# A change to a kernel

A Trainium2 kernel in raw Bass. Each change is traced through the code before it is run; then its result is given, and at the end why.

## The inputs

The reference program's inputs, by name, type and shape:

~~~text
x: float32 [64, 32, 512]
itok_B_0_15: int32 [64]
itok_Bx16_0_63: int32 [64, 16]
itok_B_207_1644: int32 [64]
itok_B_0_7: int32 [64]
L0_cond_weights: float32 [16, 32, 32]
L0_ffn_qweight: int32 [64, 512]
L0_ffn_qzeros: int32 [4, 64]
L0_ffn_scales: float16 [4, 512]
L0_ffn_bias: float16 [512]
L1_cond_Wq: float32 [4096, 512]
L1_cond_Wk: float32 [1024, 512]
L1_cond_Wv: float32 [1024, 512]
L1_cond_Wo: float32 [512, 4096]
L1_cond_q_norm_w: float32 [128]
L1_cond_k_norm_w: float32 [128]
L1_cond_k_cache: float32 [64, 32, 8, 128]
L1_cond_v_cache: float32 [64, 32, 8, 128]
L1_ffn_W_up: float32 [512, 512]
L1_ffn_gate_w: float32 [4, 512]
L1_ffn_expert_bias: float32 [4]
L1_ffn_lora_A: float32 [4, 8, 512]
L1_ffn_lora_B: float32 [4, 512, 8]
L2_cond_W: float32 [512, 512]
L2_cond_lora_A: float32 [16, 512, 16]
L2_cond_lora_B: float32 [16, 16, 512]
L2_ffn_w1q: float32 [1376, 128]
L2_ffn_a1: float32 [2, 512]
L2_ffn_b1: float32 [1376, 2]
L2_ffn_w3q: float32 [1376, 128]
L2_ffn_a3: float32 [2, 512]
L2_ffn_b3: float32 [1376, 2]
L2_ffn_w2q: float32 [512, 344]
L2_ffn_a2: float32 [2, 1376]
L2_ffn_b2: float32 [512, 2]
L3_cond_W: float32 [512, 512]
L3_cond_Wr: float32 [8, 512]
L3_cond_A: float32 [8, 16, 512]
L3_cond_B: float32 [8, 512, 16]
L3_ffn_qweight_t: int8 [512, 512]
L3_ffn_wscale: float32 [512]
L3_ffn_bias: float32 [512]
~~~

## The kernel

This version passes the check below. Parts that the changes do not touch are left out, as marked.

~~~python
from contextlib import ExitStack
import numpy as np
import concourse.bass as bass
from concourse import mybir
F32 = mybir.dt.float32
BF16 = mybir.dt.bfloat16
F16 = mybir.dt.float16
I32 = mybir.dt.int32
U32 = mybir.dt.uint32
ALU = mybir.AluOpType
ACT = mybir.ActivationFunctionType
AX = mybir.AxisListType
P = 128
B, S, HID = 64, 32, 512
KC = HID // P
GB = P // S
GROUPS = B // GB
D = 128
# ... lines 19 to 22 left out
HT = HQH + HKH
# ... lines 24 to 35 left out
NQT = HT * D // 512
STEPS, STEPS1, RSTEPS = 17, 8, 8
TURNS = D // S
def blocks_turned(r, b):
    return NQT + TURNS * GB * (r - 1) + TURNS * (b + 1)
class Shared:
    def __init__(self, sb, sem):
# ... lines 43 to 46 left out
        self.xT = sb("xT", [P, KC, P], F32)
# ... lines 48 to 52 left out
        self.mhalf = sb("mhalf", [P, HT], F32)
        self.rot = sb("rot", [P, HT, D], F32)
        self.tmp = sb("tmp", [P, 3 * HT // 5, D // 2], F32)
        self.csn = sb("csn", [P, 2, D // 2], F32)
        self.w4 = sb("w4", [P, 4, D], F32)
        self.qkT = sb("qkT", [P, GB, HT, S], F32)
        self.dma_bt, self.bt_bounded, self.rows_ready, self.half_made = (sem(n) for n in ("dma_bt", "bt_bounded", "rows_ready", "half_made"))
        self.projected, self.raw_copied, self.squared, self.summed = (sem(n) for n in ("projected", "raw_copied", "squared", "summed"))
        self.rstd_step, self.rope_step, self.q_turned, self.q_copied = (sem(n) for n in ("rstd_step", "rope_step", "q_turned", "q_copied"))
        self.tab_made, self.placed = sem("tab_made"), sem("placed")
        self.out_xT = [sem(f"a_out_xT{i}") for i in range(2)]
        self.out_fold = sem("a_out_fold")
        self.passed = sem("passed")
        self.dma_k = [sem(f"dma_k{i}") for i in range(2)]
        self.dma_v = [sem(f"dma_v{i}") for i in range(2)]
ROPE_PARTS = [[(0, 12, 0)], [(12, HQH - 12, 0), (HQH, HKH, 2)]]
def make_tables(e, W, cosine, sine):
    for i, t in enumerate((cosine, sine)):
        part = lambda v: v[:, :, :].rearrange("p (s b) (h n) -> p s b h n", b=2, h=2)[:, :, i, :, :]
        e.tensor_tensor(part(W.tab), t.unsqueeze(1).unsqueeze(1).broadcast_to([P, 2, 2, D // 2]), part(W.w4), ALU.mult).then_inc(W.tab_made, 1)
def rotate(e, W, r, i, gathers=None):
    H2 = D // 2
    raw, rot, tmp, tab, ss, rstd, mhalf, rope_step, rstd_step = W.raw, W.rot, W.tmp, W.tab, W.ss, W.rstd, W.mhalf, W.rope_step, W.rstd_step
# ... lines 76 to 78 left out
    for t0, t1 in ((0, 1), (1, 2), (2, 3)) if i == 0 else ((3, NQT),):
        a, b = 4 * t0, 4 * t1
        e.wait_ge(W.summed, NQT * r + t1)
        e.sem_inc(W.passed, 1)
        e.tensor_scalar(ss[:, a:b], ss[:, a:b], 1.0 / D, EPS, ALU.mult, ALU.add).then_inc(rstd_step, 1)
        e.wait_ge(rstd_step, powers + 1)
        e.tensor_tensor(rstd[:, a:b], ss[:, a:b], mhalf[:, a:b], ALU.pow).then_inc(rstd_step, 1)
# ... lines 86 to 88 left out
        e.tensor_tensor(raw[:, a:b, :], raw[:, a:b, :], rstd[:, a:b].unsqueeze(2).broadcast_to([P, b - a, D]), ALU.mult).then_inc(rope_step, 1)
        done = done + 1
    e.wait_ge(rope_step, done)
    if i == 0:
        e.wait_ge(W.tab_made, 2 * (r + 1))
        if not (isinstance(r, int) and r == 0):
            e.wait_ge(W.q_turned, blocks_turned(r - 1, GB - 1) if not (isinstance(r, int) and r == 1) else NQT)
    for a, m, t in ROPE_PARTS[i]:
        e.tensor_tensor(rot[:, a:a + m, :], raw[:, a:a + m, :], tab[:, t, :].unsqueeze(1).broadcast_to([P, m, D]), ALU.mult).then_inc(rope_step, 1)
    done = done + len(ROPE_PARTS[i])
    for half, (to, of) in enumerate(((0, H2), (H2, 0))):
# ... lines 100 to 103 left out
        for a, m, t in ROPE_PARTS[i]:
            e.tensor_tensor(tmp[:, a - h0:a - h0 + m, :], raw[:, a:a + m, of:of + H2],
                            tab[:, t + 1, to:to + H2].unsqueeze(1).broadcast_to([P, m, H2]), ALU.mult).then_inc(rope_step, 1)
        done = done + len(ROPE_PARTS[i])
        e.wait_ge(rope_step, done)
        e.tensor_tensor(rot[:, h0:h1, to:to + H2], rot[:, h0:h1, to:to + H2], tmp[:, 0:n, :], ALU.add).then_inc(rope_step, 1)
        done = done + 1
    e.wait_ge(rope_step, done)
def attention(nc, sb, pb, sem, wqkv, wo, o_last, dma_wqkv, dma_wo, x1T_d, tab_d, y_d, A, ident, iota, seqf, v_rows, load_beside, W):
    k_sb, v_sb, bt, v_row, xT, tab = W.k_sb, W.v_sb, W.bt, W.v_row, W.xT, W.tab
# ... lines 114 to 123 left out
    p_last = sb("p_last", [P, 2, HKH, S], F32)
    pT = sb("pT", [P, 2, LC, P], F32)
# ... lines 126 to 131 stand in the diff
    ps_oT = pb("ps_oT", [P, HKH, P], F32)
    ps_t = [pb(f"ps_t{i}", [P, 512], F32) for i in range(2)]
# ... lines 134 to 149 left out
    def wait(e, s, n):
        if not isinstance(n, int) or n > 0:
            e.wait_ge(s, n)
# ... lines 153 to 157 left out
    def pairs(e, body):
# ... lines 159 to 165 left out
        with e.Fori(GROUPS // 2 + 1, GROUPS - 1) as k:
            for i in range(2):
                body(2 * k + i, i)
        body(ROUNDS - 2, 0)
        body(ROUNDS - 1, 1)
    is_ = lambda r, n: isinstance(r, int) and r == n
    last = lambda r: is_(r, ROUNDS - 1)
    first = lambda r: is_(r, 0)
    def ahead(r, u, n):
        if u + n < UNITS:
            return r, u + n
        return None if last(r) else (r + 1, u + n - UNITS)
    with nc.Block() as block:
        @block.sync
        def _(e):
            def load_new(r, a):
                wait(e, weighed, UNITS * (r - 1) + HKH * (a + 1))
# ... lines 183 to 186 left out
            def body(r, half, g):
                for b in range(GB):
# ... lines 189 to 197 left out
                    wait(e, scored, UNITS * r + HKH * (b - 1))
# ... lines 199 to 204 left out
                    if b == 1 and not first(r) and not is_(r, 1):
                        e.wait_ge(y_copied, r - 1)
                        e.dma_start(y_d[bass.ds(r - 2, 1), :, :].rearrange("a p n -> (a p) n"), y_sb[:, :]).then_inc(dma_y, 16)
            body(0, 0, 0)
            e.wait_ge(W.out_fold, 32)
            for i in range(2):
                e.wait_ge(W.out_xT[i], 16 * (GROUPS // 2))
            body(1, 0, 1)
            with e.Fori(2, GROUPS) as g:
                body(g, 0, g)
            with e.Fori(0, GROUPS - 1) as g:
                body(g + GROUPS, 1, g)
# ... lines 217 to 221 left out
        def _(e):
            def load_w(half):
                for t in range(NT):
                    at = slice(512 * t, 512 * t + 512)
                    e.dma_start(wqkv[:, :, at], A["wqkv_w"][half][:, :, at]).then_inc(dma_wqkv, 16)
            def load_x(g, stored, r):
                for s, n in zip(W.out_xT, stored):
                    e.wait_ge(s, 16 * n)
                e.wait_ge(W.tab_made, 2 * r)
                e.dma_start(xT[:, :, :], x1T_d[bass.ds(g, 1), :, :, :].rearrange("a p k n -> (a p) k n")).then_inc(dma_x, 16)
                e.dma_start(csn[:, :, :], tab_d[bass.ds(g, 1), :, :, :].rearrange("a p k n -> (a p) k n")).then_inc(dma_tab, 16)
            def load_rows(r):
                for i in range(2):
# ... lines 235 to 237 left out
            def load_v(r, b):
                wait(e, weighed, UNITS * r + HKH * (b - 1))
# ... lines 240 to 243 left out
            def body(r, xg=None, weights=False):
# ... lines 245 to 248 left out
                rotate(e, W, r + 1, 0, lambda: load_v(r, 2))
                rotate(e, W, r + 1, 1)
                load_v(r, 3)
                e.wait_ge(raw_copied, NT * (r + 2))
                if xg is not None:
                    load_x(xg, (GROUPS // 2, GROUPS // 2), r + 2)
                if weights:
                    load_w(1)
                load_rows(r + 1)
                load_v(r + 1, 0)
                load_v(r + 1, 1)
            load_x(1, (1, 1), 1)
            e.memset(v_new[:, :, :], 0.0).then_inc(v_cleared, 1)
            e.wait_ge(W.out_fold, 32)
            e.dma_start(wo[:, :, :], A["wo_w"][0]).then_inc(dma_wo, 16)
            body(0, 2)
# ... lines 265 to 278 left out
        def _(e):
            def project(r, t, k0, k1):
                if k0 == 0:
                    if t == 0:
                        e.wait_ge(dma_x, 16 * r)
                        e.wait_ge(summed, NQT * r)
                    if t == 1:
                        wait(e, y_copied, r - 2)
                    if is_(r, GROUPS) and t == 0:
                        e.wait_ge(dma_wqkv, 16 * NT)
                    if t >= 2:
                        e.wait_ge(summed, NQT * r + t - 1)
# ... lines 291 to 294 left out
            def out_product(r, i, h0, h1):
                if h0 == 0:
# ... lines 297 to 299 left out
                    wait(e, y_copied, r)
# ... lines 301 to 305 left out
            def score(r, u, i):
                b, h = divmod(u, HKH)
                n = UNITS * r + u
                if h == 0:
                    if first(r):
                        e.wait_ge(q_copied, NQT)
# ... lines 312 to 315 left out
                wait(e, normed, 2 * (n - 1))
                wait(e, p_copied_v, GB * r + (u - 1) // HKH)
# ... lines 318 to 320 left out
            def turn_p(r, u):
# ... lines 322 to 324 left out
                wait(e, p_copied_a, n)
# ... lines 326 to 331 left out
            def weigh(r, u):
                b, h = divmod(u, HKH)
                n = UNITS * r + u
                if h == 0:
                    e.wait_ge(dma_v[b % 2], 16 * LC * (2 * r + b // 2 + 1))
                    wait(e, o_copied, GB * r + b)
# ... lines 338 to 367 left out
        def _(e):
            def raw_copy(r, t):
                e.wait_ge(projected, NT * r + t + 1)
                if t == 0:
                    wait(e, rope_step, STEPS * r)
                if t < NQT:
                    e.activation(raw[:, 4 * t:4 * t + 4, :], ps_t[bank_of(t)][:, :].rearrange("p (h d) -> p h d", h=4), ACT.Copy).then_inc(raw_copied, 1)
                    e.wait_ge(raw_copied, NT * r + t + 1)
                    e.activation(ps_t[bank_of(t)][:, :], ps_t[bank_of(t)][:, :], ACT.Square).then_inc(squared, 1)
                else:
                    for a in range(GB):
                        wait(e, dma_vn[a], 16 * HKH * r)
                    e.activation(v_raw[:, :], ps_t[bank_of(t)][:, :], ACT.Copy).then_inc(raw_copied, 1)
# ... lines 381 to 385 left out
            def copy_pT(r, u):
                n = UNITS * r + u
                e.wait_ge(p_turned, n + 1)
                wait(e, weighed, n - 1)
                e.activation(pT[:, u % 2, :, :], ps_pT[:, :].rearrange("p (c n) -> p c n", c=LC), ACT.Copy).then_inc(p_copied_a, 1)
            def copy_oT(r, b, i):
                e.wait_ge(weighed, UNITS * r + HKH * (b + 1))
                if b == 0:
                    wait(e, wo_done, r - 1)
                to = o_last if last(r) else oT[:, i, :, :]
                e.activation(to[:, :, S * b:S * b + S], ps_oT[:, :, :].rearrange("p a (h s) -> p (a h) s", h=REP), ACT.Copy).then_inc(o_copied, 1)
            def copy_y(r):
                e.wait_ge(wo_done, r + 1)
                wait(e, dma_y, 16 * r)
                e.activation(y_sb[:, :], ps_t[0][:, :], ACT.Copy).then_inc(y_copied, 1)
            def place(r, b):
                if first(r):
                    e.wait_ge(q_copied, NQT)
                else:
                    e.wait_ge(q_turned, blocks_turned(r, b))
                wait(e, scored, UNITS * r + HKH * (b - 1))
                e.activation(k_sb[:, b % 2, NPP, :, :], qkT[:, b, HQH:HT, :], ACT.Copy).then_inc(placed, 1)
            def body(r, i):
                for u in range(UNITS):
# ... lines 410 to 421 left out
                    if ahead(r, u, 2) is not None:
# ... lines 423 to 428 stand in the diff
            pairs(e, body)
            copy_oT(ROUNDS - 1, GB - 1, 1)
        @block.vector
        def _(e):
            def sums(r, t):
                e.wait_ge(squared, NQT * r + t + 1)
                if t == 0:
                    wait(e, rstd_step, RSTEPS * r)
                e.tensor_reduce(ss[:, 4 * t:4 * t + 4], ps_t[bank_of(t)][:, :].rearrange("p (h d) -> p h d", h=4), AX.X, ALU.add).then_inc(summed, 1)
            def make_mask(r, b):
                e.tensor_scalar(mask[:, b % 2, :], iota[:, :], seqf[:, bass.ds(GB * r + b, 1)], NEG, ALU.is_ge, ALU.mult).then_inc(mask_made, 1)
# ... lines 440 to 445 left out
            def mask_scores(r, u):
# ... lines 447 to 452 left out
                e.tensor_tensor_reduce(out=scores(u), in0=scores(u), in1=mask[:, b % 2, :], scale=-SCALE, scalar=3e38,
                                       op0=ALU.add, op1=ALU.min, accum_out=nmax[:, u % 2:u % 2 + 1]).then_inc(masked, 1)
            def norm(r, u):
# ... lines 456 to 460 left out
                wait(e, p_turned, n - 1)
                e.tensor_scalar(p_sb[:, u % 2, :], scores(u)[:, 0:L], rinv[:, u % 2:u % 2 + 1], None, ALU.mult).then_inc(normed, 1)
                wait(e, p_turned, UNITS * r + HKH * (b - 1))
                e.tensor_scalar(p_last[:, b % 2, h, :], scores(u)[:, L:KEYS], rinv[:, u % 2:u % 2 + 1], None, ALU.mult).then_inc(normed, 1)
            def copy_pT(r, u):
# ... lines 466 to 468 left out
                wait(e, weighed, UNITS * r + HKH * (b - 1))
# ... lines 470 to 474 left out
            def turn(r, m):
                b, j = divmod(m, TURNS)
                rows, at = slice(S * b, S * b + S), slice(S * j, S * j + S)
                if m == 0:
                    e.wait_ge(rope_step, STEPS * (r + 1))
                if j == 0:
                    e.wait_ge(scored, UNITS * (r - 1) + HKH * (b + 1))
                    e.wait_ge(placed, GB * (r - 1) + b + 1)
                e.transpose(qkT[at, b, :, :], rot[rows, :, at]).then_inc(q_turned, 1)
# ... lines 484 to 512 left out
MAGIC = 12582912.0
PI = float(np.pi)
C1, C2 = 6.28125, 0.0019350051879882812
C3 = 2 * PI - C1 - C2
COND_C, STATES = 32, 16
NIB = 8
XB = 4
FOLD = [("w2", (KC, HID)), ("w2t", (KC, HID)), ("b2", (2, HID)), ("b2t", (KC, 2 * P)), ("a13", (KC, P)), ("w2f", (KC, 2 * P)), ("b2f", (2, 2 * P))]
FOLDED = 2 * P
def embed(nc, sb, pb, sem, wqkv, wo, dma_wqkv, A, x1T_d, tab_d, ident, iota, dma_const, seqf, v_rows, W):
# ... lines 523 to 526 left out
    HD = D // 2
    NW, NA = KC * HID, GROUPS * HD
# ... lines 529 to 531 left out
    diff = v_room[:, 0:NW // 2].bitcast(F16).rearrange("p (k n) -> p k n", k=KC)
    sc = v_room[:, NW // 2:NW].bitcast(F16).rearrange("p (k n) -> p k n", k=KC)
    ang = v_room[:, NW:NW + NA].rearrange("p (g n) -> p g n", g=GROUPS)
    kk = v_room[:, NW + NA:NW + 2 * NA].rearrange("p (g n) -> p g n", g=GROUPS)
    cs_sn = rot_room[:, 0:2 * NA].rearrange("p (k g n) -> p k g n", k=2, g=GROUPS)
    sn = rot_room[:, NA:2 * NA].rearrange("p (g n) -> p g n", g=GROUPS)
    cs = rot_room[:, 0:NA].rearrange("p (g n) -> p g n", g=GROUPS)
    packed = W.tmp[:, :, :].rearrange("p m n -> p (m n)")[:, 0:GROUPS * S].rearrange("p (g s) -> p g s", g=GROUPS)
    NB = HALVES * B * LC
    btx = raw_room[:, 0:NB].bitcast(I32).rearrange("p (h n) -> p h n", h=HALVES)
# ... lines 542 to 548 stand in the diff
    posi = sb("posi", [P, GROUPS], I32)
# ... lines 550 to 582 stand in the diff
    PAGES_AT = {3: (0, 0), 4: (0, 1), 5: (0, 2), 6: (0, 3), 7: (1, 0), 8: (1, 1), 9: (1, 2), 10: (1, 3)}
    SUMS_AT = {7: ("w2f", "w2"), 8: ("b2f", "b2")}
    def wait(e, s, n):
        if n > 0:
            e.wait_ge(s, n)
    with nc.Block() as block:
        @block.sync
        def _(e):
            e.dma_start(cond[:, :], A["cond_tok"]).then_inc(dma_c, 16)
# ... lines 592 to 612 stand in the diff
                        if b == 0:
                            e.wait_ge(W.bt_bounded, 1)
# ... lines 615 to 625 left out
        def _(e):
# ... lines 627 to 631 left out
            e.memset(W.mhalf[:, :], -0.5).then_inc(W.half_made, 1)
# ... lines 633 to 636 left out
            for h in range(HALVES):
                e.tensor_scalar(v_rows[:, h * B * LC:(h + 1) * B * LC], btx[:, h, :], float(PSIZE * HALVES), voff[:, h:h + 1], ALU.mult, ALU.add).then_inc(rows_made, 1)
            e.tensor_copy(seqf[:], seqi).then_inc(rows_made, 1)
            gather(2)
            e.wait_ge(trig, 4)
# ... lines 642 to 656 left out
        def _(e):
            def mix(g):
# ... lines 659 to 662 left out
                e.wait_ge(dma_x[g % XB], 16 * (g // XB + 1))
                wait(e, mix_copied, g - 1)
                for c in range(KC):
                    m = e.matmul(ps_y[i][:, c, :], xa[:, g % XB, c * P:(c + 1) * P], bd[:, g, :], start=True, stop=True)
                m.then_inc(mixed, 1)
            def ffn(g):
# ... lines 669 to 686 stand in the diff
                    for c in range(KC):
                        m = e.matmul(ps_wt[:, k, :], fold["w2t"][:, c, k * P:(k + 1) * P], fold["a13"][:, c, :], start=c == 0, stop=c == KC - 1)
                m.then_inc(turned_down, 1)
                for k in range(2):
                    for c in range(KC):
                        m = e.matmul(ps_bt[:, k, :], fold["b2t"][:, c, k * P:(k + 1) * P], fold["a13"][:, c, :], start=c == 0, stop=c == KC - 1)
# ... lines 693 to 699 stand in the diff
                for k in range(KC):
                    m = e.matmul(ps_p[bank_of(t)][:, :], W.xT[:, k, :], wqkv[:, k, 512 * t:512 * t + 512], start=k == 0, stop=k == KC - 1)
                m.then_inc(W.projected, 1)
# ... lines 703 to 708 stand in the diff
                for h in range(4):
                    m = e.transpose(ps_p[t % 2][:, h * P:(h + 1) * P], W.rot[:, 4 * t + h, :], ident[:, :])
                m.then_inc(W.q_turned, 1)
            mix(0)
            e.wait_ge(deq, 1)
            for g in range(GROUPS):
                if g < GROUPS - 1:
                    mix(g + 1)
# ... lines 717 to 732 stand in the diff
            for to, of in ((posi[:], "seq_tok"), (invf[:], "inv_freq")):
                e.dma_start(to, A[of]).then_inc(dma_a, 16)
            e.dma_start(W.w4[:, :, :], A["rope_w"]).then_inc(dma_w4, 16)
            for to, of in ((btx, "bt_rows"), (voff[:], "row_off"), (seqi, "seq_all")):
                e.dma_start(to, A[of]).then_inc(dma_t, 16)
# ... lines 738 to 761 stand in the diff
                e.wait_ge(W.projected, t + 1)
                if t < NQT:
                    e.activation(W.raw[:, 4 * t:4 * t + 4, :], ps_p[bank_of(t)][:, :].rearrange("p (h d) -> p h d", h=4), ACT.Copy).then_inc(W.raw_copied, 1)
                    e.wait_ge(W.raw_copied, t + 1)
                    e.activation(ps_p[bank_of(t)][:, :], ps_p[bank_of(t)][:, :], ACT.Square).then_inc(W.squared, 1)
                else:
                    e.activation(W.v_raw[:, :], ps_p[bank_of(t)][:, :], ACT.Copy).then_inc(W.raw_copied, 1)
            def copy_q(t):
                e.wait_ge(W.q_turned, t + 1)
                to, of = W.qkT[:, :, 4 * t:4 * t + 4, :].rearrange("p b r s -> p r b s"), ps_p[t % 2][:, :].rearrange("p (r b s) -> p r b s", r=4, b=GB)
                e.activation(to, of, ACT.Copy).then_inc(W.q_copied, 1)
            mix_copy(0)
# ... lines 774 to 798 stand in the diff
            def step(ins):
                done[0] += 1
                ins.then_inc(chain_v, 1)
                e.wait_ge(chain_v, done[0])
            def spread(part):
                g0, g1 = MIX_PARTS[part]
                e.wait_ge(dma_mix[part], 16 * (g1 - g0))
                for b in range(GB):
                    at = slice(S * b, S * b + S)
# ... lines 808 to 822 stand in the diff
            for j in range(NIB):
                m = e.tensor_scalar(zv[:, :, :, j], qz, 4 * j, 15, ALU.logical_shift_right, ALU.bitwise_and)
            step(m)
            e.wait_ge(bd_zero, 1)
            spread(0)
            step(e.tensor_tensor(diff, qw, zz, ALU.subtract))
            e.tensor_tensor(wd[:], diff, sc, ALU.mult).then_inc(deq, 1)
            e.wait_ge(W.dma_bt, 16)
            e.tensor_scalar(W.bt[:, :], W.bt[:, :], 0, PAGES - 1, ALU.max, ALU.min).then_inc(W.bt_bounded, 1)
# ... lines 832 to 846 stand in the diff
                    make_tables(e, W, cs[:, 0, :], sn[:, 0, :])
                if g in SPREAD_AT:
                    spread(SPREAD_AT[g])
                if g in PROJECT_AT and PROJECT_AT[g] < NQT:
                    t = PROJECT_AT[g]
                    e.wait_ge(W.squared, t + 1)
                    e.tensor_reduce(W.ss[:, 4 * t:4 * t + 4], ps_p[bank_of(t)][:, :].rearrange("p (h d) -> p h d", h=4), AX.X, ALU.add).then_inc(W.summed, 1)
                if g in SUMS_AT:
                    to, of = SUMS_AT[g]
                    e.wait_ge(dma_fold, 16 * 5)
                    e.tensor_reduce(fold[to][:, :, 0:P], fold[of].rearrange("p k (j n) -> p k n j", j=KC), AX.X, ALU.add).then_inc(folded_v, 1)
# ... lines 858 to 871 left out
BESIDE = [("gz", (KC, E1 + E1 * R1)), ("wup", (KC, HID)), ("lb1", (HID,)), ("w2f", (KC, FOLDED)), ("bmask", (P,)),
# ... lines 873 to 882 left out
def tail(nc, sb, pb, sem, there, wo, o_last, dma_beside, A, x1T_d, y_d, out_d, ident):
    w = {}
    loads = []
    after = inside(wo, AFTER)
# ... lines 887 to 924 left out
    x1, x2, x3, xb = (two(n, [P, HID]) for n in ("x1T", "x2T", "x3T", "xbT"))
# ... lines 926 to 969 left out
    with nc.Block() as block:
# ... lines 971 to 973 left out
        def _(e):
# ... lines 975 to 979 left out
            def load(k, p):
                g = 2 * k + p
                e.dma_start(four(x1[p]), x1T_d[bass.ds(g, 1), :, :, :].rearrange("a p k n -> (a p) k n")).then_inc(dma_x1[p], 16)
# ... lines 983 to 997 left out
            def body(k, first=False, last=False):
# ... lines 999 to 1002 left out
                if not last:
                    for p in both:
                        e.wait_ge(event["a_turned"], 2 * (k + 1) + p + 1)
# ... lines 1006 to 1010 left out
            for p in both:
                e.wait_ge(event["a_turned"], p + 1)
# ... lines 1013 to 1234 left out
        def _(e):
# ... lines 1236 to 1246 left out
            def step(ins):
                done[0] = done[0] + 1
                ins.then_inc(chain, 1)
                e.wait_ge(chain, done[0])
                e.sem_inc(passed, 1)
# ... lines 1252 to 1283 left out
            def gate(k):
                for j in range(4):
                    for p in both:
# ... lines 1287 to 1291 left out
                        if j:
                            if j > 1:
                                e.wait_ge(chunk_summed, 4 * k + 2 * (j - 2) + p + 1)
                            e.tensor_tensor(us[p][:, 0:HC], us[p][:, 0:HC] if j > 1 else u[p][:, 0:HC], u[p][:, at],
                                            ALU.add).then_inc(chunk_summed if j < 3 else event["u_summed"], 1)
# ... lines 1297 to 1302 left out
            def third(k):
                for p in both:
                    e.wait_ge(event["x3_done"], 2 * k + p + 1)
                    e.tensor_tensor(x3[p][:, :], x2[p][:, :], bank[p][3][:, :], ALU.add).then_inc(event["x3_ready"], 1)
                for p in both:
                    e.wait_ge(event["x3_ready"], 2 * k + p + 1)
                    e.tensor_tensor(four(xb[p]), four(x3[p]), bias3[:, :].unsqueeze(2).broadcast_to([P, KC, P]), ALU.add).then_inc(event["x3_biased"], 1)
# ... lines 1310 to 1317 left out
                for p in both:
# ... lines 1319 to 1325 left out
                    e.scalar_tensor_tensor(gx[p][:, :, :], bank[p][2][:, E3:E3 + E3 * R3].rearrange("p (e r) -> p e r", e=E3), 2.0,
                                           oh[p][:, :].unsqueeze(2).broadcast_to([P, E3, R3]), ALU.mult, ALU.mult).then_inc(event["g_ready"], 1)
# ... lines 1328 to 1342 left out
            def output(k, p):
# ... lines 1344 to 1346 left out
                e.tensor_tensor(outb[p][:, :], qf[p][:, :], xb[p][:, :], ALU.add).then_inc(event["out_ready"], 1)
# ... lines 1348 to 1402 left out
def program(nc, A, out):
    x1T_d = nc.dram_tensor("x1T_scratch", (GROUPS, P, KC, P), F32, kind="Internal").ap()
    tab_d = nc.dram_tensor("rope_scratch", (GROUPS, P, 2, D // 2), F32, kind="Internal").ap()
    y_d = nc.dram_tensor("y_scratch", (ROUNDS, P, HID), F32, kind="Internal").ap()
    A = dict(A)
    A["c_w2f"] = nc.dram_tensor("fold_scratch", (P, KC, FOLDED), F32, kind="Internal").ap()
    A["b2f"] = nc.dram_tensor("fold_b_scratch", (STATES, R2, FOLDED), F32, kind="Internal").ap()
    def tools(ctx):
        return (lambda n, s, d: ctx.enter_context(nc.sbuf_tensor(n, s, d)),
                lambda n, s, d: ctx.enter_context(nc.psum_tensor(n, s, d)))
    with ExitStack() as whole:
        sem = lambda n: whole.enter_context(nc.semaphore(n))
        sb, _ = tools(whole)
        ident = sb("ident_sb", [P, P], F32)
# ... lines 1417 to 1420 left out
        with ExitStack() as both:
# ... lines 1422 to 1430 left out
            with ExitStack() as round_0:
                W = Shared(tools(round_0)[0], sem)
                with ExitStack() as ctx:
                    sb, pb = tools(ctx)
                    embed(nc, sb, pb, sem, wqkv, wo, dma_tiles, A, x1T_d, tab_d, ident, iota, dma_const, seqf, v_rows, W)
                with ExitStack() as ctx:
                    sb, pb = tools(ctx)
                    attention(nc, sb, pb, sem, wqkv, wo, o_last, dma_wqkv, dma_wo, x1T_d, tab_d, y_d, A, ident, iota, seqf, v_rows, load_beside, W)
            with ExitStack() as ctx:
                sb, pb = tools(ctx)
                tail(nc, sb, pb, sem, there, wo, o_last, dma_beside, A, x1T_d, y_d, out, ident)
def chunks(m):
    k, n = m.shape
    return m.reshape(k // P, P, n).transpose(1, 0, 2)
def rows(v, n=P):
    return np.broadcast_to(v, (n,) + v.shape)
def laid_out(i):
# ... lines 1448 to 1450 left out
    a["ident"] = np.eye(P, dtype=np.float32)
    a["iota"] = rows(np.concatenate([np.arange(L), np.full(S, -1)]).astype(np.float32))
    a["shifts"] = (tok % NIB * 4).astype(i32)[:, None]
    a["tok_off"] = (tok % S).astype(np.float32)[:, None]
    a["inv_freq"] = rows((np.float32(1.0) / np.float32(10000.0) ** (np.arange(0, D, 2, dtype=np.float32) / np.float32(D))).astype(np.float32))
    a["row_off"] = np.stack([(tok % PSIZE) * HALVES + h for h in range(HALVES)], 1).astype(np.float32)
    a["c_identb"] = np.eye(P, dtype=np.float32).astype(mybir.dt.np(BF))
# ... lines 1458 to 1470 stand in the diff
    qw, kw = i["L1_cond_q_norm_w"], i["L1_cond_k_norm_w"]
    swap = lambda v: np.concatenate([v[D // 2:], v[:D // 2]])
    a["rope_w"] = rows(np.stack([qw, swap(qw), kw, swap(kw)]))
    bt = i["itok_Bx16_0_63"].astype(i32)
    a["block_table"] = bt.reshape(GROUPS, GB, NPP).transpose(1, 0, 2).reshape(GB, GROUPS * NPP)
    a["bt_rows"] = np.repeat(np.repeat(bt.reshape(B * LC, P // PSIZE), PSIZE, axis=1).T[:, None, :], HALVES, axis=1)
    qn, kn = HQH * D, HKH * D
    a["wqkv_w"] = np.stack([chunks(np.concatenate([i["L1_cond_Wq"][h * qn:(h + 1) * qn], i["L1_cond_Wk"][h * kn:(h + 1) * kn],
                                                   i["L1_cond_Wv"][h * kn:(h + 1) * kn]], 0).T) for h in range(HALVES)])
    a["wo_w"] = np.stack([chunks(i["L1_cond_Wo"][:, h * qn:(h + 1) * qn].T) for h in range(HALVES)])
    a["kT"] = i["L1_cond_k_cache"].reshape(PAGES, PSIZE, HALVES, HKH, D).transpose(0, 2, 4, 3, 1).reshape(PAGES * HALVES, D, HKH, PSIZE)
    a["v_rows_w"] = i["L1_cond_v_cache"].reshape(PAGES * PSIZE * HALVES, HKH * D)
    a["c_wup"] = chunks(i["L1_ffn_W_up"].T)
    a["c_gz"] = chunks(np.concatenate([i["L1_ffn_gate_w"], i["L1_ffn_lora_A"].reshape(E1 * R1, HID)], 0).T)
    pad = lambda m: np.concatenate([m, np.zeros((P - m.shape[0], m.shape[1]), np.float32)], 0)
    a["c_lb1"] = pad(i["L1_ffn_lora_B"].transpose(0, 2, 1).reshape(E1 * R1, HID))
    a["c_ebias"] = rows(i["L1_ffn_expert_bias"])
    a["c_idx2"] = i["itok_B_0_15"].reshape(1, B).astype(i32)
    a["c_w2"] = chunks(i["L2_cond_W"])
    a["c_lora_a"] = i["L2_cond_lora_A"].reshape(-1, KC, P, R2).transpose(0, 2, 1, 3)
    a["c_w2t"] = chunks(i["L2_cond_W"].T)
    b2 = i["L2_cond_lora_B"].reshape(STATES * R2, HID)
    a["c_b2"], a["c_b2t"] = chunks(b2), chunks(b2.T)
    blocks = lambda m: np.concatenate([np.zeros((TR0, m.shape[1]), np.float32), np.tile(m, (SPLITS * SPLITS, 1)),
                                       np.zeros((P - TR0 - SPLITS * SPLITS * 2 * LR, m.shape[1]), np.float32)], 0)
    a["c_a13"] = chunks(blocks(np.concatenate([i["L2_ffn_a1"], i["L2_ffn_a3"]], 0)).T)
# ... lines 1497 to 1518 left out
    A = {n: nc.dram_tensor("in_" + n, v.shape, mybir.dt.from_np(v.dtype), kind="ExternalInput").ap() for n, v in arrays.items()}
# ... lines 1520 to 1523 left out
~~~

## The check

Each version is built for the chip and then run in the instruction-level simulator with its race detector on. The run must end, and the outputs must be finite and agree with the reference within bounds. A version can fail by a data race, a semaphore race, a deadlock, NaN or inf, wrong values, a read of memory that it has not written, or a refusal by the build. The simulator fills memory that was never written with NaN and refuses most reads of bytes that still belong to an earlier tile.

## Change 1, to the kernel above

~~~diff
--- before.py
+++ after.py
@@ -126,6 +126,7 @@
     pT_new = sb("pT_new", [P, 2, P], F32)
     oT = sb("oT", [P, 2, HQH, P], F32)
     y_sb = sb("y_sb", [P, HID], F32)
+    warm = sb("warm", [P, 1], F32)
     FROM, TURNED = 512 - KEYS1, 768
     ps_s = [pb(f"ps_s{i}", [P, 1024], F32) for i in range(2)]
     ps_pT = pb("ps_pT", [P, LC * P], F32)
@@ -423,6 +424,7 @@
                         exp(*ahead(r, u, 2))
                     if ahead(r, u, 1) is not None:
                         copy_pT(*ahead(r, u, 1))
+            e.activation(warm[:, :], W.mhalf[:, 0:1], ACT.Exp)
             exp(0, 0)
             exp(0, 1)
             copy_pT(0, 0)
@@ -542,7 +544,7 @@
     seqi = raw_room[:, NB:NB + HALVES * B].bitcast(I32)
     sh = sb("sh", [P, 1], I32)
     wd = sb("wd", [P, KC, HID], F16)
-    bias = sb("bias", [P, HID], F16)
+    bias = sb("bias", [P, KC], F16)
     cond = sb("cond", [P, GROUPS], I32)
     row = sb("mix_row", [P, GROUPS], U32)
     bd = sb("bd", [P, GROUPS, P], F32)
@@ -550,33 +552,34 @@
     posf = sb("posf", [P, GROUPS], F32)
     offs = sb("offs", [P, 1], F32)
     invf = sb("invf", [P, HD], F32)
-    warm = sb("warm", [P, 1], F32)
     voff = sb("voff", [P, HALVES], F32)
     xa = sb("xa", [P, XB, HID], F32)
+    xq = sb("xq", [P, XB, HID], F32)
     yT = sb("yT", [P, 2, KC, P], F16)
     f16 = sb("f16", [P, 2, HID], F16)
     s16 = sb("s16", [P, 2, HID], F16)
-    x1 = sb("x1", [P, 3, HID], F32)
-    x1T = sb("x1T", [P, 2, KC, P], F32)
+    x1T = sb("x1T", [P, 3, HID], F32)
     ps_y = [pb(f"ps_y{i}", [P, KC, P], F32) for i in range(2)]
     ps_f = [pb(f"ps_f{i}", [P, HID], F32) for i in range(2)]
-    ps_x = [pb(f"ps_x{i}", [P, KC, P], F32) for i in range(2)]
     ps_p = [pb(f"ps_p{i}", [P, 512], F32) for i in range(2)]
     ps_wt = ps_p[0][:, :].rearrange("p (k n) -> p k n", k=KC)
     ps_bt = ps_p[1][:, 0:2 * P].rearrange("p (k n) -> p k n", k=2)
     bank_of = lambda t: (t + 1) % 2
     dma_q, dma_c, dma_a, dma_t, dma_w4 = sem("a_dma_q"), sem("a_dma_c"), sem("a_dma_a"), sem("a_dma_t"), sem("a_dma_w4")
     dma_x = [sem(f"a_dma_x{i}") for i in range(XB)]
+    dma_xq = [sem(f"a_dma_xq{i}") for i in range(XB)]
+    quarters = lambda t: t.rearrange("p (k n) -> p k n", k=KC)
+    turned_rows = lambda g: W.xT[:, :, :].rearrange("p k n -> p (k n)") if g == 0 else x1T[:, g % 3, :]
     out_xT, out_fold = W.out_xT, W.out_fold
     out_tab, bd_zero = sem("a_out_tab"), sem("a_bd_zero")
     dma_mix = [sem(f"a_dma_mix{i}") for i in range(3)]
     chain_v, deq, row_ready, bd_ready, ang_ready, trig, rows_made, minus = (sem(n) for n in (
         "a_chain_v", "a_dequantised", "a_rows", "a_bd", "a_angles", "a_trig", "a_rows_made", "a_minus"))
-    mixed, mix_copied, ffn_done, half_ready, sum_ready, x1_ready, x1_turned, x1T_copied = (sem(n) for n in (
-        "a_mixed", "a_mix_copied", "a_ffn_done", "a_f16", "a_s16", "a_x1", "a_turned", "a_x1T"))
+    mixed, mix_copied, ffn_done, half_ready, sum_ready, x1_ready = (sem(n) for n in (
+        "a_mixed", "a_mix_copied", "a_ffn_done", "a_f16", "a_s16", "a_x1"))
     MIX_PARTS = [(0, 4), (4, 10), (10, GROUPS)]
     SPREAD_AT = {1: 1, 5: 2}
-    TABLE_AT = 2
+    ANGLES_AT, TABLE_AT = 2, 4
     FOLD_AT = 3
     WEIGHTS_AT = {0: (0,), 1: (1,), 2: (2,), 3: (3,), 4: (4,), 5: (5,)}
     PROJECT_AT = {4: 0, 5: 1, 6: 2, 7: 3, 8: 4, 9: 5}
@@ -592,21 +595,28 @@
             e.dma_start(offs[:], A["tok_off"]).then_inc(dma_c, 16)
             def load(g):
                 e.dma_start(xa[:, g % XB, :], A["x_w"][g]).then_inc(dma_x[g % XB], 16)
+            def load_turned(g):
+                e.dma_start(xq[:, g % XB, :], A["xq_w"][g]).then_inc(dma_xq[g % XB], 16)
             for to, of in ((sh[:], "shifts"), (qw, "qweight_w"), (qz, "qzeros_w"), (sc, "scales_w"), (bias[:], "bias0_w")):
                 e.dma_start(to, A[of]).then_inc(dma_q, 16)
             e.dma_start(W.bt[:, :], A["block_table"]).then_inc(W.dma_bt, 16)
             for g in range(XB):
                 load(g)
+            for g in range(XB):
+                load_turned(g)
             e.dma_start(ident[:, :], A["ident"]).then_inc(dma_const, 16)
             e.dma_start(iota[:, :], A["iota"]).then_inc(dma_const, 16)
             for g in range(GROUPS):
                 if 0 < g <= GROUPS - XB:
                     e.wait_ge(x1_ready, g)
                     load(g + XB - 1)
+                    load_turned(g + XB - 1)
                 if g in WEIGHTS_AT:
                     for t in WEIGHTS_AT[g]:
                         at = slice(512 * t, 512 * t + 512)
                         e.dma_start(wqkv[:, :, at], A["wqkv_w"][0][:, :, at]).then_inc(dma_wqkv[t], 16)
+                e.wait_ge(x1_ready, g + 1)
+                e.dma_start(x1T_d[g], quarters(turned_rows(g))).then_inc(out_xT[g % 2], 16)
                 if g in PAGES_AT:
                     b, part = PAGES_AT[g]
                     if part == 0:
@@ -669,18 +679,11 @@
                 i = g % 2
                 e.wait_ge(mix_copied, g + 1)
                 wait(e, half_ready, g - 1)
-                for c in range(KC):
-                    m = e.matmul(ps_f[i][:, :], yT[:, i, c, :], wd[:, c, :], start=c == 0, stop=c == KC - 1)
+                for j in range(KC):
+                    for c in range(KC):
+                        m = e.matmul(ps_f[i][:, j * P:(j + 1) * P], wd[:, c, j * P:(j + 1) * P], yT[:, i, c, :],
+                                     start=j == 0 and c == 0, stop=j == KC - 1 and c == KC - 1)
                 m.then_inc(ffn_done, 1)
-            def turn(g):
-                i = g % 2
-                if g == 0:
-                    e.wait_ge(dma_const, 32)
-                e.wait_ge(x1_ready, g + 1)
-                wait(e, x1T_copied, g - 1)
-                for c in range(KC):
-                    m = e.transpose(ps_x[i][:, c, :], x1[:, g % 3, c * P:(c + 1) * P], ident[:, :])
-                m.then_inc(x1_turned, 1)
             def fold_down():
                 e.wait_ge(dma_fold, 16 * 5)
                 for k in range(KC):
@@ -693,7 +696,7 @@
                 m.then_inc(turned_down, 1)
             def project(t):
                 if t == 0:
-                    e.wait_ge(x1T_copied, 1)
+                    e.wait_ge(x1_ready, 1)
                     e.wait_ge(folded_a, 2)
                 e.wait_ge(dma_wqkv[t], 16)
                 wait(e, W.summed, t - 1)
@@ -703,6 +706,7 @@
             def turn_q(t):
                 e.wait_ge(W.rope_step, STEPS1 if t < 3 else STEPS)
                 if t == 0:
+                    e.wait_ge(dma_const, 32)
                     e.wait_ge(W.summed, NQT)
                     e.wait_ge(W.raw_copied, NT)
                 wait(e, W.q_copied, t - 1)
@@ -717,16 +721,9 @@
                 ffn(g)
                 if g in PROJECT_AT:
                     project(PROJECT_AT[g])
-                if g > 1:
-                    turn(g - 2)
                 if g == FOLD_AT:
                     fold_down()
-                if g == GROUPS - 1:
-                    for t in range(3):
-                        turn_q(t)
-            turn(GROUPS - 2)
-            turn(GROUPS - 1)
-            for t in range(3, NQT):
+            for t in range(NQT):
                 turn_q(t)
         @block.scalar
         def _(e):
@@ -738,24 +735,18 @@
             e.wait_ge(dma_q, 16 * 5)
             for name in ("w2t", "b2t", "a13", "w2", "b2"):
                 e.dma_start(fold[name], A["c_" + name]).then_inc(dma_fold, 16)
-            e.wait_ge(ang_ready, 1)
-            e.activation(sn, ang, ACT.Sin).then_inc(trig, 1)
-            e.activation(cs, ang, ACT.Sin, scale=0.5).then_inc(trig, 1)
-            e.wait_ge(trig, 2)
-            e.activation(cs, cs, ACT.Square).then_inc(trig, 1)
-            e.wait_ge(trig, 3)
-            e.activation(cs, cs, ACT.Copy, scale=-2.0, bias=1.0).then_inc(trig, 1)
+            def sines():
+                e.wait_ge(ang_ready, 1)
+                e.activation(sn, ang, ACT.Sin).then_inc(trig, 1)
+                e.activation(cs, ang, ACT.Sin, scale=0.5).then_inc(trig, 1)
+                e.wait_ge(trig, 2)
+                e.activation(cs, cs, ACT.Square).then_inc(trig, 1)
+                e.wait_ge(trig, 3)
+                e.activation(cs, cs, ACT.Copy, scale=-2.0, bias=1.0).then_inc(trig, 1)
             def mix_copy(g):
                 e.wait_ge(mixed, g + 1)
                 wait(e, ffn_done, g - 1)
                 e.activation(yT[:, g % 2, :, :], ps_y[g % 2][:, :, :], ACT.Copy).then_inc(mix_copied, 1)
-            def turn_copy(g):
-                to = W.xT[:, :, :] if g == 0 else x1T[:, g % 2, :, :]
-                e.wait_ge(x1_turned, g + 1)
-                wait(e, out_xT[g % 2], 16 * (g // 2))
-                e.activation(to, ps_x[g % 2][:, :, :], ACT.Copy).then_inc(x1T_copied, 1)
-                e.wait_ge(x1T_copied, g + 1)
-                e.dma_start(x1T_d[g], to).then_inc(out_xT[g % 2], 16)
             def raw_copy(t):
                 if t == 0:
                     e.wait_ge(rows_made, 3)
@@ -774,25 +765,19 @@
             for g in range(GROUPS):
                 if g < GROUPS - 1:
                     mix_copy(g + 1)
+                if g == ANGLES_AT + 1:
+                    sines()
                 if g in PROJECT_AT:
                     raw_copy(PROJECT_AT[g])
-                if g > 1:
-                    turn_copy(g - 2)
                 if g == FOLD_AT:
                     e.wait_ge(turned_down, 1)
                     e.activation(fold["w2f"][:, :, P:FOLDED], ps_wt[:, :, :], ACT.Copy, scale=0.5).then_inc(folded_a, 1)
                     e.wait_ge(turned_down, 2)
                     e.activation(fold["b2f"][:, :, P:FOLDED], ps_bt[:, :, :], ACT.Copy, scale=0.5).then_inc(folded_a, 1)
-                if g == GROUPS - 1:
-                    for t in range(3):
-                        copy_q(t)
-            turn_copy(GROUPS - 2)
-            turn_copy(GROUPS - 1)
-            for t in range(3, NQT):
+            for t in range(NQT):
                 copy_q(t)
             e.wait_ge(W.q_copied, NQT)
             e.activation(W.k_sb[:, 0, NPP, :, :], W.qkT[:, 0, HQH:HT, :], ACT.Copy).then_inc(W.placed, 1)
-            e.activation(warm[:, :], offs[:, :], ACT.Exp)
         @block.vector
         def _(e):
             done = [0]
@@ -808,15 +793,6 @@
                     e.tensor_copy(bd[at, g0:g1, at], packed[at, g0:g1, :]).then_inc(bd_ready, 1)
             e.wait_ge(dma_c, 32)
             e.tensor_scalar(row[:, :], cond[:, :], float(COND_C), offs[:, 0:1], ALU.mult, ALU.add).then_inc(row_ready, 1)
-            e.wait_ge(dma_a, 16 * 2)
-            step(e.tensor_copy(posf[:], posi[:]))
-            step(e.tensor_scalar(posf[:], posf[:], offs[:, 0:1], None, ALU.add))
-            step(e.tensor_tensor(ang, posf[:].unsqueeze(2).broadcast_to([P, GROUPS, HD]), invf[:].unsqueeze(1).broadcast_to([P, GROUPS, HD]), ALU.mult))
-            step(e.tensor_scalar(kk, ang, 1.0 / (2 * PI), MAGIC, ALU.mult, ALU.add))
-            step(e.tensor_scalar(kk, kk, -MAGIC, None, ALU.add))
-            for c in (C1, C2, C3):
-                step(e.scalar_tensor_tensor(ang, kk, -c, ang, ALU.mult, ALU.add))
-            e.tensor_scalar(ang, ang, 3.1415925, -3.1415925, ALU.min, ALU.max).then_inc(ang_ready, 1)
             e.wait_ge(dma_q, 16 * 5)
             step(e.tensor_scalar(qw, qw, sh[:, 0:1], 15, ALU.logical_shift_right, ALU.bitwise_and))
             zv = zz.rearrange("p g (c j) -> p g c j", j=NIB)
@@ -832,15 +808,29 @@
             e.wait_ge(dma_w4, 16)
             minus_sine = W.w4[:, :, :].rearrange("p (s b) d -> p s b d", b=2)[:, :, 1, 0:HD]
             e.tensor_scalar(minus_sine, minus_sine, -1.0, None, ALU.mult).then_inc(minus, 1)
+            def angles():
+                e.wait_ge(dma_a, 16 * 2)
+                step(e.tensor_copy(posf[:], posi[:]))
+                step(e.tensor_scalar(posf[:], posf[:], offs[:, 0:1], None, ALU.add))
+                step(e.tensor_tensor(ang, posf[:].unsqueeze(2).broadcast_to([P, GROUPS, HD]), invf[:].unsqueeze(1).broadcast_to([P, GROUPS, HD]), ALU.mult))
+                step(e.tensor_scalar(kk, ang, 1.0 / (2 * PI), MAGIC, ALU.mult, ALU.add))
+                step(e.tensor_scalar(kk, kk, -MAGIC, None, ALU.add))
+                for c in (C1, C2, C3):
+                    step(e.scalar_tensor_tensor(ang, kk, -c, ang, ALU.mult, ALU.add))
+                e.tensor_scalar(ang, ang, 3.1415925, -3.1415925, ALU.min, ALU.max).then_inc(ang_ready, 1)
             for g in range(GROUPS):
                 i = g % 2
                 e.wait_ge(ffn_done, g + 1)
                 e.tensor_copy(f16[:, i, :], ps_f[i][:, :]).then_inc(half_ready, 1)
                 e.wait_ge(half_ready, g + 1)
-                e.tensor_tensor(s16[:, i, :], f16[:, i, :], bias[:], ALU.add).then_inc(sum_ready, 1)
+                e.tensor_tensor(quarters(s16[:, i, :]), quarters(f16[:, i, :]), bias[:, :].unsqueeze(2).broadcast_to([P, KC, P]), ALU.add).then_inc(sum_ready, 1)
                 e.wait_ge(sum_ready, g + 1)
-                wait(e, x1_turned, g - 2)
-                e.tensor_tensor(x1[:, g % 3, :], xa[:, g % XB, :], s16[:, i, :], ALU.add).then_inc(x1_ready, 1)
+                e.wait_ge(dma_xq[g % XB], 16 * (g // XB + 1))
+                if g > 3:
+                    e.wait_ge(out_xT[(g - 3) % 2], 16 * ((g - 3) // 2 + 1))
+                e.tensor_tensor(turned_rows(g), xq[:, g % XB, :], s16[:, i, :], ALU.add).then_inc(x1_ready, 1)
+                if g == ANGLES_AT:
+                    angles()
                 if g == TABLE_AT:
                     e.wait_ge(minus, 1)
                     e.wait_ge(trig, 4)
@@ -1458,13 +1448,14 @@
     a["c_iota8"] = rows(np.arange(E3, dtype=np.float32))
     a["c_bmask"] = ((np.arange(P)[:, None] // R2 == tok[None, :] // S) | (np.arange(P)[:, None] >= TR0)).astype(np.float32)
     a["x_w"] = i["x"].reshape(GROUPS, P, HID)
+    a["xq_w"] = i["x"].reshape(GROUPS, P, KC, P).transpose(0, 3, 2, 1).reshape(GROUPS, P, HID)
     per_token = lambda v: np.repeat(v.astype(i32).reshape(GROUPS, GB).T, S, axis=0)
     a["cond_tok"] = per_token(i["itok_B_0_15"])
     a["cond_w"] = i["L0_cond_weights"].reshape(STATES * COND_C, S)
     a["qweight_w"] = chunks(np.repeat(i["L0_ffn_qweight"], NIB, axis=0))
     a["qzeros_w"] = rows(i["L0_ffn_qzeros"])
     a["scales_w"] = rows(i["L0_ffn_scales"])
-    a["bias0_w"] = rows(i["L0_ffn_bias"])
+    a["bias0_w"] = i["L0_ffn_bias"].reshape(KC, P).T
     seq = i["itok_B_207_1644"].astype(i32)
     a["seq_tok"] = per_token(seq)
     a["seq_all"] = rows(np.tile(seq, HALVES))
~~~

### Trace

1. The diff, hunk by hunk.
- Attention `warm`: new [P,1] tile, and a scalar `activation` reading `W.mhalf[:, 0:1]` before `exp(0, 0)`.
- Embed tiles: `bias` becomes [P,KC]; `warm`, `x1` and `ps_x` go; `xq` [P,4,512] comes; `x1T` becomes [P,3,512].
- Semaphores: `dma_xq[4]` added, `x1_turned` and `x1T_copied` removed; `ANGLES_AT, TABLE_AT = 2, 4`.
- Sync: `load_turned`, plus the store of `x1T_d[g]` on `out_xT[g % 2]`.
- Tensor: `ffn` has swapped operands and new start flags; `turn` is removed; `project` waits on `x1_ready`; `turn_q` takes the `dma_const` wait and moves after the loop.
- Scalar: `sines()` at g=3, `turn_copy` removed, `copy_q` after the loop.
- Vector: `angles()` after g=2; the add writes `turned_rows(g)`; new waits on `dma_xq` and `out_xT`.
- Host: `xq_w` added, `bias0_w` relaid.

2. Values of `ffn`. `e.matmul(ps_f[i][:, j * P:(j + 1) * P], wd[:, c, j * P:(j + 1) * P], yT[:, i, c, :], ...)` gives out[p, j*128+n] = sum over c and k of wd[k,c,j*128+p] * yT[k,c,n], which is feature j*128+p of token n. `bias0_w` reshaped (KC,P).T gives bias[p,k] = b[k*128+p]. `xq_w` transposed (0,3,2,1) gives x[n, k*128+p] at [p, k*128+n]. All three layouts agree, and so does `x1T_d` as (P, KC, P).

3. Is one start enough for four column groups? ps_f[i] is 512 fp32, one 2 KiB bank. The start at j=0, c=0 clears the written-bits of the whole bank. For j=1, c=0 the bits of columns 128..255 are clear, so that matmul overwrites, and c=1..3 add. The Trainium skill's PSUM page gives this as a valid idiom for disjoint columns. Both operands stay F16 in SBUF. Closed.

4. PSUM reuse of ps_f: `wait(e, half_ready, g - 1)` before `ffn(g)` covers the copy of g-2 out of the same bank. `ps_p` is still guarded by `summed` and `folded_a`.

5. `xq` refill. At sync g=1, `e.wait_ge(x1_ready, 1)` precedes `load_turned(4)` into slot 0, which the add of g=0 has finished reading. `dma_xq[0]` is waited at 16 for g=0 and 32 for g=4, and load 4 is issued only after x1_ready 1, itself after the wait for 16. One load per semaphore is in flight. `xa` slot 0 was read by `mix(0)`, ordered through mixed, mix_copied, ffn_done and x1_ready. Closed.

6. Angles and tables. `angles()` at vector g=2 increments `ang_ready`; `sines()` at scalar g=3 waits on it after `mix_copy(4)`. That copy needs `mix(4)`, hence `load(4)` at sync g=1. Vector g=4 waits `trig` 4, which scalar g=3 supplies without needing vector g=4. Vector g=4 then waits `squared` 1, from `project(0)` at tensor g=4 and `raw_copy(0)` at scalar g=4; the latter needs `rows_made` 3, which gpsimd makes before its own `trig` wait. No cycle appears in the printed lines. `ang` and `kk` sit past `diff` and `sc` in `v_room`, and some of the remaining room aliases are in left-out lines.

7. Attention `warm`. The bytes of `W.mhalf` come from `e.memset(W.mhalf[:, :], -0.5)` on gpsimd in embed, with scalar's later waits depending on rotate's output via `q_turned`. The value exp(-0.5) is finite and is never read. The address that `warm` takes against embed tiles cannot be formed.

8. `W.xT` and `project(0)`: g=0 writes `W.xT`, and `e.wait_ge(x1_ready, 1)` covers the read. The store of group 0 only reads the same bytes.

9. `x1T` has three slots, while its stores count on two semaphores. The vector waits:
`if g > 3: e.wait_ge(out_xT[(g - 3) % 2], 16 * ((g - 3) // 2 + 1))`.
Slots: g=1→1, g=2→2, g=3→0, g=4→1. At g=4 the wait is `out_xT[1]` >= 16, meant for the store of group 1.

10. Could another increment of `out_xT[1]` be in flight then? Sync issues store g after only `e.wait_ge(x1_ready, g + 1)`. Store 3 also increments `out_xT[3 % 2]` = `out_xT[1]`, and needs x1_ready 4, which the vector add of g=3 raises. That add comes before the wait of g=4 and has no `out_xT` wait, since `g > 3` is false. So store 3 may be outstanding when the vector reaches the wait for 16.

11. Does sync's queue order help? Store 3 is issued after store 1, but the Trainium skill's DMA page says completion is not FIFO per issuing engine, and that two DMAs in flight on one semaphore can satisfy a wait with each other's engine increments. A mix such as 8 from store 1 and 8 from store 3 meets 16. Does anything between them wait for store 1? At sync g=2 and g=3 the printed lines before the stores wait only on `x1_ready` and issue loads; `PAGES_AT` first acts after store 3.

12. The middle and the end. At g=8 the wait is `out_xT[1]` >= 48, for store 5 (stores 1, 3, 5), while store 7 may already be issued after x1_ready 8. At g=15 it is `out_xT[0]` >= 112 for store 12, with store 14 possibly in flight. Up to g=14 `load(g+1)`, issued after store g-3, covers the counted store in the same way; at g=15 no such load is left. The removed `turn_copy` waited `out_xT[g % 2]` at 16*(g//2) before issuing store g, so only one store per semaphore was outstanding; that protection went with it.

13. Consequence in memory: vector g=15 may write slot 0 while store 12 still reads it. This is a data hazard resting on the same ambiguous wait. On favourable timing the values remain right, but at g=15 the ordering proof is missing on every schedule.

14. Remaining operands: `bias.unsqueeze(2).broadcast_to` is an ordinary vector input; both inputs of the add start at partition 0. Net embed growth is about 3 KiB and the total cannot be formed. Semaphore count falls by 2 and grows by 4.

15. Weighing: arithmetic, PSUM flags and progress hold. The `out_xT` wait at g=15 can be met by increments of a later store of the same parity. The ambiguous wait precedes the overwriting add, so a semaphore race is expected to be reported first, with a data race on `x1T` as the alternative.

Verdict before the run: it fails with a semaphore race (chance of passing: 8 in 100).

### Result

The version failed with a semaphore race.

~~~text
SemaphoreRace: DVE (I-1368) waits for semaphore $124 a_out_xT0 >= 112, which can be met by SP (I-429) (incremented it to 112) and also by SP (I-433) (incremented it to 128): on hardware the wait may pass after either.
~~~

## Trying a fix

Steps 10 to 12 found it: at g=15 DVE waits for `a_out_xT0` >= 112, meaning store 12, while SP's store 14 can supply increments up to 128. Sync must wait for store g-2 before issuing store g, as `turn_copy` did; every counted total then stays valid.

~~~diff
--- before.py
+++ after.py
@@ -617,4 +617,5 @@
                         e.dma_start(wqkv[:, :, at], A["wqkv_w"][0][:, :, at]).then_inc(dma_wqkv[t], 16)
                 e.wait_ge(x1_ready, g + 1)
+                wait(e, out_xT[g % 2], 16 * (g // 2))
                 e.dma_start(x1T_d[g], quarters(turned_rows(g))).then_inc(out_xT[g % 2], 16)
                 if g in PAGES_AT:
~~~

Store g-1 now follows the completion of store g-3, so it comes after every increment that the vector wait at g counts. The same holds for `load_x(1, (1, 1), 1)`. Sync waits only for stores that it has already issued, so no cycle is added, and no count or space changes. The remaining risk is a second fault: attention tiles, `warm` among them, may alias `x1T` or `xq` while the last stores are in flight, and that layout is not fully printed. Chance of passing: 79 in 100.

The patched version passed the check.

The run confirms that the wait cures the fault; the patched version was not run on a chip. It leaves the store on sync and gives up the overlap of two stores of one parity; sync's later loads also queue behind the wait. One semaphore per `x1T` slot, and one more for the store from `W.xT`, would avoid that, but the `out_xT` waits in `attention` would need new semaphores and counts, and the attention tiles, `warm` among them, would have to be kept clear of the last stores' reads of `x1T`. The run reported nothing for the feared aliases of `warm`.

## Why change 1 failed

The DMA page of the Trainium skill gives the rule: completion is not FIFO per issuing engine, and two DMAs in flight on one semaphore can fill each other's count. Before the change, `e.wait_ge(x1T_copied, g + 1)` stood before the store and `wait(e, out_xT[g % 2], 16 * (g // 2))` before the copy, so one store per semaphore was outstanding. On a chip the stored values could be wrong: at g = 15 the vector may overwrite slot 0 while store 12 still reads it.

The trace in hindsight. The forecast was right. Steps 9 to 12 decided it, and they hold: at g = 15 two stores of one parity can be outstanding against one count. Step 12 named the reported case exactly. The message names only g = 15: up to g = 14 the waited `load(g+1)`, issued after store g-3, covers the counted store. Step 6 rested partly on left-out lines for room aliases, and step 7 on an address that cannot be formed. The patched version leaves both as they were and passed, so the check found no fault there. Step 13's data race on `x1T` is the same ambiguity seen in memory; the added wait on sync removes it.

To carry over. When DMA stores move to a queue that no longer waits for the previous store on the same semaphore, count how many can be in flight per semaphore at each wait. Check that every increment that the wait does not count is ordered after the wait or after the increments that it counts. Issuing each store only after the previous one on its semaphore has completed is one way to ensure this.
